# A change to a kernel

A Trainium2 kernel in raw Bass. Each change is traced through the code before it is run; then its result is given, and at the end why.

## The inputs

From the reference program:

~~~python
kernel_name = 'mk_perceiver_d2_seqx_r4_0d64d1'
~~~

The reference program's inputs, by name, type and shape:

~~~text
x: float32 [16, 64, 256]
ctx_1024: float32 [16, 256, 256]
itok_BxS_0_1023: int32 [16, 64]
itok_BxS2_0_2047: int32 [16, 256]
mask_1x1xSxS2_bk0: bool [1, 1, 64, 256]
L0_xattn_Wq: float32 [256, 256]
L0_xattn_bq: float32 [256]
L0_xattn_Wk: float32 [256, 256]
L0_xattn_bk: float32 [256]
L0_xattn_Wv: float32 [256, 256]
L0_xattn_bv: float32 [256]
L0_xattn_Wo: float32 [256, 256]
L0_xattn_bo: float32 [256]
L0_attn_in_proj_w: float32 [768, 256]
L0_attn_out_proj_w: float32 [256, 256]
L0_ffn_w_qkv: float32 [256, 768]
L0_ffn_w_o: float32 [256, 256]
L0_ffn_g1: float32 [256]
L0_ffn_b1: float32 [256]
L0_ffn_wg: float32 [256, 8]
L0_ffn_w1: float32 [8, 256, 1024]
L0_ffn_bb1: float32 [8, 1024]
L0_ffn_w2: float32 [8, 1024, 256]
L0_ffn_bb2: float32 [8, 256]
L0_ffn_g2: float32 [256]
L0_ffn_b2: float32 [256]
L1_xattn_q1_w: float32 [256, 256]
L1_xattn_q2_w: float32 [256, 256]
L1_xattn_kv1_w: float32 [512, 256]
L1_xattn_kv2_w: float32 [512, 256]
L1_xattn_proj_w: float32 [256, 256]
L1_xattn_proj_b: float32 [256]
L1_xattn_norm_w: float32 [256]
L1_xattn_lambda_1: float32 [1, 16, 1, 1]
L1_xattn_lambda_2: float32 [1, 16, 1, 1]
L1_attn_decay_logit: float32 [256]
L1_attn_W: float32 [256, 256]
L1_attn_b: float32 [256]
L1_attn_conv_w: float32 [256, 1, 5]
L1_attn_conv_b: float32 [256]
L1_ffn_W_in: float32 [2040, 256]
L1_ffn_b_in: float32 [2040]
L1_ffn_W_out: float32 [256, 2040]
~~~

## The kernel

This version passes the check below. Parts that the changes do not touch are left out, as marked.

~~~python
from contextlib import ExitStack
import numpy as np
import concourse.bass as bass
from concourse import mybir
F32 = mybir.dt.float32
I32 = mybir.dt.int32
BF16 = mybir.dt.bfloat16
F32R = mybir.dt.float32r
U8 = mybir.dt.uint8
ALU = mybir.AluOpType
ACT = mybir.ActivationFunctionType
X_AXIS = mybir.AxisListType.X
P = 128
B, S, D = 16, 64, 256
SK = 256
N = B * S
# ... lines 17 to 48 left out
for _name, _n in (("ident", P), ("head", HG), ("even", 1), ("odd", 1), ("causal", S), ("cos", S), ("sin", S),
                  ("ones", 1), ("eps", 1), ("half", 2),
# ... lines 51 to 55 left out
def wge(eng, sem, value):
    if not isinstance(value, int) or value > 0:
        eng.wait_ge(sem, value)
# ... lines 59 to 92 left out
class Ring:
# ... lines 94 to 96 left out
    def to_fill(self, pe):
        wge(pe, self.drained, self.fills - len(self.banks) + 1)
# ... lines 99 to 104 left out
def build(nc, a, out):
    ctx = ExitStack()
    with ctx:
# ... lines 108 to 117 left out
        QT = at("QT", 0, [P, C, N])
# ... lines 119 to 135 left out
        qs = at("qs", 32, [P, 4, P])
# ... lines 137 to 150 left out
        rows = sb("rows", [P, len(ROWS), D])
        bb2 = sb("bb2", [E, D])
        maskb = sb("maskb", [P, SK], U8)
        bias_x = sb("bias_x", [P, SK])
        lam = sb("lam", [P, 2 * PAIRS])
        slab_a, slab_w = slab, nc.sbuf_base
        big_a = sb("big_a", [P, 8192])
        slab = nc.sbuf_base
        big_b = sb("big_b", [P, 8192])
        xb_hi = at("xb_hi", 0, [P, 2, C, SLOTS], F32R)
        xb_lo = at("xb_lo", 4, [P, 2, C, SLOTS], F32R)
        gact = at("gact", 8, [P, 2, BANK])
        h_hi = at("h_hi", 12, [P, 2, BANK], F32R)
        h_lo = at("h_lo", 16, [P, 2, BANK], F32R)
        yb = at("yb", 20, [P, 2, 2, D])
        xs = at("xs", 24, [P, 2, 2, D])
        picked = big_b[:, :].rearrange("p (k t d) -> p k t d", k=2, t=2 * TILES)[:, :, 0:TILES, :]
        VT = big_a[:, 0:TILES * D].rearrange("p (t d) -> p t d", t=TILES)
        VH = big_a[:, TILES * D:3 * TILES * D].rearrange("p (t b d) -> p t b d", t=TILES, b=2)
        wraw = big_a[:, :].rearrange("p (s w) -> p s w", s=4)
        ps = ctx.enter_context(nc.psum_tensor("ps", [P, 8, BANK], F32))
        def v(name):
            lo, hi = VEC[name]
            return vec[:, lo:hi]
        def k(name):
            lo, hi = CON[name]
            return con[:, lo:hi]
        ident = k("ident")
        s_in = {n: sem("in_" + n) for n in ("x", "con", "vec", "rows", "mask", "bb2", "wg")}
        s_w = [sem(f"weights_in_{i}") for i in range(2)]
        s_tree_w = sem("tree_weights_in")
        s_tree_b = sem("tree_biases_in")
        s_tree_hi = sem("tree_weights_rounded")
        s_tree_lo = sem("tree_weights_split")
        s_xh = sem("tile_rounded")
        s_th = sem("tree_block_rounded")
        s_out = sem("out_stored")
        s_dve = sem("vector_step")
        s_act = sem("scalar_step")
        s_var = sem("variance_ready")
        s_std = sem("deviation_ready")
        s_xn = sem("normalised_tile")
        s_xt = sem("transposed_block_in_sbuf")
        s_fa, s_da = sem("bank_filled_for_scalar"), sem("bank_drained_by_scalar")
        s_fd, s_dd = sem("bank_filled_for_vector"), sem("bank_drained_by_vector")
        s_w_free = sem("stage_weights_free")
        ringA = Ring(s_fa, s_da, [0, 1, 2, 3])
        ringD = Ring(s_fd, s_dd, [4, 5, 6, 7])
        names = ["l0x", "l0a", "l0f", "l1x"]
        st = {}
        for n in names:
# ... lines 202 to 208 stand in the diff
        s_sel = sem("chosen_experts_ready")
        s_gw = sem("gate_weights_ready")
        s_gwT = sem("gate_weights_transposed")
        s_slot = sem("slots_ready")
        s_blk = sem("blocks_experts_ready")
        s_zero = sem("slots_zeroed")
        s_zmem = sem("zeros_ready")
        s_scat = sem("tokens_scattered")
        s_pick = [sem(f"outputs_picked_{pair}") for pair in range(TILES // 2)]
        s_e_in = [sem(f"expert_weights_in_{i}") for i in range(4)]
        s_b_in = [sem(f"hidden_biases_in_{i}") for i in range(2)]
        s_x_in = [sem(f"block_tokens_in_{i}") for i in range(2)]
        s_xbT = sem("block_tokens_transposed")
        s_xhi = sem("block_tokens_rounded")
        s_xlo = sem("block_tokens_split")
        s_whi = sem("weights_rounded")
        s_wlo = sem("weights_split")
        s_hid = sem("hidden_filled")
        s_gelu = sem("gelu_done")
        s_hhi = sem("hidden_rounded")
        s_h1 = sem("hidden_split")
        s_y = sem("expert_unit_done")
        s_yev = sem("block_output_in_sbuf")
        s_ys = [sem(f"block_output_stored_{b}") for b in range(2)]
        s_ret = sem("retention_ready")
        s_sq = sem("squares_ready")
        s_squares = sem("sums_of_squares_filled")
        s_dk = sem("decays_ready")
        s_norm = sem("rms_ready")
        s_projw = sem("scaled_projection_ready")
        s_xslot = sem("tile_copied")
        s_logit = sem("logits_filled")
        s_lread = sem("logits_read")
        s_silu = sem("silu_done")
        s_path = sem("path_masked")
        s_tt = sem("tree_block_transposed")
        s_tc = sem("tree_block_in_sbuf")
        s_ty = sem("tree_out_filled")
        s_tx = sem("tree_out_added")
        W = {"l0x": weights[:, 0], "l0a": weights[:, 1], "l0f": weights[:, 0], "l1x": weights[:, 1], "l1a": weights[:, 0]}
        WSLOT = {"l0x": (0, 16), "l0a": (1, 16), "l0f": (0, 32), "l1x": (1, 32), "l1a": (0, 48)}
        win = big_a[:, 0:C * WIDTH]
        wout = big_a[:, 4096:4096 + NB * D]
        slab = slab_a
        mt_hi = at("mt_hi", 0, [P, NB, P], F32R)
        mt_lo = at("mt_lo", 8, [P, NB, P], F32R)
        mt = at("mt", 16, [P, NB, P])
        wi_hi = at("wi_hi", 24, [P, C * WIDTH], F32R)
        wo_hi = at("wo_hi", 40, [P, NB * D], F32R)
        bin_b = at("bin_b", 56, [P, WIDTH])
# ... lines 259 to 297 left out
        def convolution(eng, c):
            xt = XT[:, c, :].rearrange("p (b s) -> p b s", s=S)
            y = QT[:, c, :].rearrange("p (b s) -> p b s", s=S)
# ... lines 301 to 311 left out
        def _(sp):
            sp.dma_start(con[:], a["con"]).then_inc(s_in["con"], 16)
            sp.dma_start(X[:], a["x"].rearrange("b s d -> (b s) d").rearrange("(t p) d -> p t d", p=P)).then_inc(s_in["x"], 16)
            sp.dma_start(W["l0x"][:, 0:4], a["w_l0x"].rearrange("p (w c d) -> p w c d", w=4, c=C)).then_inc(s_w[0], 16)
            sp.dma_start(vec[:], a["vec"]).then_inc(s_in["vec"], 16)
            sp.dma_start(maskb[:], a["mask"]).then_inc(s_in["mask"], 16)
            def load_ctx(s, b, sl):
                dst = ctxs[:, sl]
                src = a["ctxT"][b] if isinstance(b, int) else a["ctxT"][bass.ds(b, 1)].rearrange("o p n -> (o p) n")
                sp.dma_start(dst, src.rearrange("p (c n) -> p c n", c=C)).then_inc(s[f"ctx{sl}"], 16)
            def ctx_loop(s):
                def body(i):
                    for sl in range(2):
                        sp.wait_ge(s["ctx_split"], i * 2 + sl + 1)
# ... lines 326 to 328 left out
            def double_values(s):
                sp.wait_ge(s["kv_drained"], 4)
                for half in range(2):
                    for b in range(2):
                        sp.dma_start(VH[half * S:(half + 1) * S, :, b, :], VT[b * S:(b + 1) * S]).then_inc(s["v_doubled"], 16)
            load_ctx(st["l0x"], 0, 0)
            load_ctx(st["l0x"], 1, 1)
            sp.dma_start(rows[:], a["rows"].partition_broadcast(P).rearrange("p (r d) -> p r d", d=D)).then_inc(s_in["rows"], 16)
            sp.dma_start(W["l0a"][:, 0:6], a["w_l0a"].rearrange("p (w c d) -> p w c d", w=6, c=C)).then_inc(s_w[1], 16)
            ctx_loop(st["l0x"])
# ... lines 339 to 343 left out
            sp.dma_start(W["l0f"][:, 0:4], a["w_l0f"].rearrange("p (w c d) -> p w c d", w=4, c=C)).then_inc(s_w[0], 16)
            double_values(st["l0a"])
            sp.wait_ge(s_w_free, 2)
            sp.dma_start(W["l1x"][:, 0:6], a["w_l1x"].rearrange("p (w c d) -> p w c d", w=6, c=C)).then_inc(s_w[1], 16)
            double_values(st["l0f"])
# ... lines 349 to 351 left out
            def load_block(i, b):
                e = sp.value_load(blk[0:1, bass.ds(i * 2 + b, 1)], min_val=0, max_val=E - 1)
                for g in range(2):
                    sl = 2 * b + g
                    wge(sp, s_wlo, i * 4 * CH + (sl - 3) * CH)
                    sp.dma_start(wraw[:, sl, :], a["we"][bass.ds(e * 2 + g, 1)].rearrange("o p n -> (o p) n")).then_inc(s_e_in[sl], 16)
                    if g == 0:
                        if isinstance(i, int) and i == 0 and b == 0:
                            sp.wait_ge(s_scat, 16 * TOP * TILES)
                        wge(sp, s_xbT, i * 2 + b - 1)
                        src = moe_in.rearrange("(b s p) d -> b p s d", s=2, p=P)[bass.ds(i * 2 + b, 1)].rearrange("o p s d -> (o p) s d")
                        sp.dma_start(xs[:, b], src).then_inc(s_x_in[b], 16)
                wge(sp, s_gelu, i * 2 * UB + (b - 1) * UB)
                sp.dma_start(bb1s[:, b, :], a["bb1"][bass.ds(e, 1)].rearrange("o p m -> (o p) m")).then_inc(s_b_in[b], 16)
# ... lines 366 to 370 left out
            load_ctx(st["l1x"], 0, 0)
            load_ctx(st["l1x"], 1, 1)
            ctx_loop(st["l1x"])
            sp.wait_ge(st["l1x"]["kv_filled"], B * 3)
            sp.dma_start(win, a["w_in"]).then_inc(s_tree_w, 16)
            sp.dma_start(wout, a["w_out"]).then_inc(s_tree_w, 16)
            sp.wait_ge(st["l1x"]["p_ready"], B * 4)
# ... lines 378 to 386 left out
        def _(pe):
# ... lines 388 to 422 left out
            def kv_projection(s, maps):
                w, x = (kv_hi, kv_lo), (ctx_hi, ctx_lo)
                def project_kv(i, b, item, at):
                    sl, row = b % 2, KV_ROWS[item]
                    pe.wait_ge(s["ctx_split"], i * 2 + b + 1)
                    wge(pe, s["kv_drained"], at)
# ... lines 429 to 436 left out
                    m.then_inc(s["kv_filled"], 1)
                pe.wait_ge(s["w_split"], 2 * (maps + 1))
# ... lines 439 to 441 left out
            def cross(s, maps, project_kv, lag_ring):
                fills = maps + 1
                def scores(i, u):
                    U, sl, g, hp = i * 8 + u, u // 4 % 2, u // 2 % 2, u % 2
                    pe.wait_ge(s["qm_ready"], i * 4 + u // 2 + 1)
                    pe.wait_ge(s["kv_drained"], (i * 2 + u // 4 + 1) * fills - 1)
                    wge(pe, s["s_read"] if maps == 1 else s["exp_done"], U - lag_ring + 1)
                    for mp in range(maps):
                        bank = (u % lag_ring) * maps + mp
                        for j in range(2):
                            pr = hp * 2 + j
                            lhs = qm[:, sl, mp, g, 2 * pr:2 * pr + 2, :].rearrange("p h s -> p (h s)")
                            m = pe.matmul(ps[:, bank, j * SK:(j + 1) * SK], lhs, kts[:, sl, mp, g, :], start=True, stop=True)
                    m.then_inc(s["s_done"], 1)
                def transposes(i, u):
                    U = i * 8 + u
                    pe.wait_ge(s["p_ready"], U + 1)
                    wge(pe, s["pt_drained"], U - 1)
                    for j in range(2):
                        for half in range(2):
                            m = pe.transpose(ps[:, 4 + u % 2, (j * 2 + half) * P:(j * 2 + half + 1) * P],
                                             p1[:, u % 4, j * SK + half * P:j * SK + (half + 1) * P], ident)
                    m.then_inc(s["pt_filled"], 1)
                def values(i, u):
                    U, sl, g, hp = i * 8 + u, u // 4 % 2, u // 2 % 2, u % 2
                    pe.wait_ge(s["pt_drained"], U + 1)
                    pe.wait_ge(s["kv_drained"], (i * 2 + u // 4 + 1) * fills)
                    if hp == 0:
                        wge(pe, s["o_drained"], i * 4 + u // 2)
                    for j in range(2):
                        pr = hp * 2 + j
                        for half in range(2):
                            m = pe.matmul(ps[32 * pr:32 * pr + 32, 6, 0:P], vs[:, sl, half, g * P + 32 * pr:g * P + 32 * pr + 32],
                                          pts[:, u % 2, (j * 2 + half) * P:(j * 2 + half + 1) * P],
                                          start=(half == 0), stop=(half == 1), tile_position=(0, 32 * pr))
                    m.then_inc(s["pv_done"], 1)
                for u in range(4):
                    scores(0, u)
                transposes(0, 0)
                def body(i):
                    last = isinstance(i, int) and i == B // 2 - 1
                    for u in range(8):
                        if not (last and u + 4 >= 8):
                            scores(i, u + 4)
                        if not (last and u + 1 >= 8):
                            transposes(i, u + 1)
                        values(i, u)
                        for b, item, n in kv_step(maps, u, last):
                            project_kv(i, b, item, i * 2 * fills + n)
                run_pipelined(pe, body, B // 2)
            def self_attention(s, wo):
                def scores(i, u):
# ... lines 494 to 499 stand in the diff
                        m = pe.matmul(ps[b * S:(b + 1) * S, u % 4, :], qs[:, u % 4, b * S:(b + 1) * S],
                                      km[:, u % 2, b].rearrange("p h s -> p (h s)"), start=False, stop=True, tile_position=(0, b * S),
                                      skip_group_check=True)
                    m.then_inc(s["s_done"], 1)
                def transposes(i, u):
                    U = i * 4 + u
                    pe.wait_ge(s["p_ready"], U + 1)
                    wge(pe, s["pt_drained"], U - 1)
                    for pr in range(PAIRS):
                        m = pe.transpose(ps[:, 4 + u % 2, pr * P:(pr + 1) * P], p1[:, u % 4, pr * P:(pr + 1) * P], ident)
                    m.then_inc(s["pt_filled"], 1)
                def values(i, u):
                    U, g = i * 4 + u, u % 2
                    pe.wait_ge(s["pt_drained"], U + 1)
                    pe.wait_ge(s["v_ready"], i * 2 + u // 2 + 1)
                    wge(pe, s["o_drained"], U - 1)
                    for b in range(2):
                        for pr in range(PAIRS):
                            m = pe.matmul(ps[32 * pr:32 * pr + 32, 6 + u % 2, b * S:(b + 1) * S],
                                          vs[:, u // 2 % 2, b, g * P + 32 * pr:g * P + 32 * pr + 32],
                                          pts[:, u % 2, pr * P + b * S:pr * P + (b + 1) * S], start=True, stop=True,
                                          tile_position=(0, 32 * pr))
                    m.then_inc(s["pv_done"], 1)
                def project_out(i, tt):
                    T = i * 2 + tt
                    pe.wait_ge(s["o_drained"], (T + 1) * C)
                    wge(pe, s["proj_drained"], T)
                    for c in range(C):
                        m = pe.matmul(ps[:, 7, P:P + D], AT[:, c, tt % 2 * P:(tt % 2 + 1) * P], wo[:, c, :], start=(c == 0), stop=(c == C - 1))
                    m.then_inc(s["proj_filled"], 1)
                pe.wait_ge(s_mask16, 2)
                for u in range(4):
                    scores(0, u)
                transposes(0, 0)
                n = TILES // 2
                def body(i):
                    last = isinstance(i, int) and i == n - 1
                    for u in range(4):
                        if not last:
                            scores(i, u + 4)
                        if not (last and u + 1 >= 4):
                            transposes(i, u + 1)
                        if u % 2 == 1 and not (isinstance(i, int) and i == 0 and u == 1):
                            project_out(i, u // 2 - 1)
                        values(i, u)
                run_pipelined(pe, body, n)
                project_out(n, -1)
                pe.wait_ge(s["proj_filled"], TILES)
                pe.sem_inc(s_w_free, 1)
            def wait_weights(n):
                pe.wait_ge(s_w[WSLOT[n][0]], WSLOT[n][1])
            pe.wait_ge(s_in["con"], 16)
            wait_weights("l0x")
            w = W["l0x"]
            project_kv = kv_projection(st["l0x"], 1)
# ... lines 555 to 557 left out
            s = st["l0x"]
            pe.wait_ge(s["qk_ready"], 4)
# ... lines 560 to 575 left out
            pe.wait_ge(s["qk_ready"], 2)
            pe.wait_ge(s["kv_drained"], 4)
            self_attention(s, w[:, 5])
            wait_weights("l0f")
            w = W["l0f"]
# ... lines 581 to 585 left out
            s = st["l0f"]
            pe.wait_ge(s["qk_ready"], 8)
# ... lines 588 to 617 left out
            def block_tokens(i, b):
                sl = b % 2
                pe.wait_ge(s_x_in[sl], i * 16 + (b // 2 + 1) * 16)
                wge(pe, s_xlo, i * 2 + b)
# ... lines 622 to 625 left out
            def hidden(i, u):
# ... lines 627 to 631 left out
                wge(pe, s_gelu, i * 2 * UB + u - 3)
# ... lines 633 to 639 left out
            def expert_out(i, u):
                sl, b = u // 2 % 4, u // UB % 2
                pe.wait_ge(s_h1, i * 2 * UB + u + 1)
                if u % UB == 0:
                    wge(pe, s_yev, i * 2 + u // UB - 1)
# ... lines 645 to 668 left out
            wait_weights("l1x")
            w = W["l1x"]
            project_kv = kv_projection(st["l1x"], 2)
# ... lines 672 to 675 left out
            s = st["l1x"]
            pe.wait_ge(s["qk_ready"], 8)
# ... lines 678 to 682 left out
            for t in range(TILES):
                for c in range(C):
                    i = pe.matmul(ps[:, 0, t:t + 1], QT[:, c, t * P:(t + 1) * P], k("ones"), start=(c == 0), stop=(c == C - 1))
# ... lines 686 to 703 left out
            def tree_logits(i):
                pe.wait_ge(s_xslot, i + 1)
                wge(pe, s_lread, i)
# ... lines 707 to 712 left out
            def tree_rest(i, last):
# ... lines 714 to 716 left out
                for q in range(4):
                    wge(pe, s_th, i * 4 + q - 1)
# ... lines 719 to 724 left out
                wge(pe, s_tx, i)
# ... lines 726 to 734 left out
        def _(act):
# ... lines 736 to 779 left out
            def kv_drain(s, maps, bias):
                def drain_kv(b, item, at):
                    sl = b % 2
                    act.wait_ge(s["kv_filled"], at + 1)
# ... lines 784 to 794 left out
            def cross(s, maps, drain_kv):
# ... lines 796 to 810 left out
                def evac(i, u):
                    U = i * 8 + u
                    act.wait_ge(s["pt_filled"], U + 1)
                    wge(act, s["pv_done"], U - 1)
# ... lines 815 to 828 left out
            def self_attention(s):
# ... lines 830 to 833 left out
                def evac(i, u):
                    U = i * 4 + u
                    act.wait_ge(s["pt_filled"], U + 1)
                    wge(act, s["pv_done"], U - 1)
                    act.activation(pts[:, u % 2, :], ps[:, 4 + u % 2, :], ACT.Copy).then_inc(s["pt_drained"], 1)
                def extract(i, u):
                    act.wait_ge(s["pv_done"], i * 4 + u + 1)
                    if u % 2 == 0:
                        wge(act, s["proj_filled"], i * 2 + u // 2 - 1)
# ... lines 843 to 861 left out
            drain_kv = kv_drain(st["l0x"], 1, v("bk"))
            drain_transposed(0)
            for h in range(2):
                drain_transposes(h)
                drain_features(h, QT, st["l0x"]["qk_ready"], v("bq"))
            cross(st["l0x"], 1, drain_kv)
# ... lines 868 to 873 left out
            for h in range(2):
                drain_transposes(h)
                drain_features(h, QT, st["l0f"]["qk_ready"])
                drain_features(h, KT, st["l0f"]["qk_ready"])
                drain_tokens(h, VT, st["l0f"]["kv_drained"])
            self_attention(st["l0f"])
# ... lines 880 to 893 left out
            def gelu(i, u):
                b = u // UB
                act.wait_ge(s_hid, i * 2 * UB + u + 1)
                wge(act, s_h1, i * 2 * UB + u - 1)
# ... lines 898 to 904 left out
            def round_hidden(i, u):
                act.wait_ge(s_gelu, i * 2 * UB + u + 1)
                wge(act, s_y, i * 2 * UB + u - 1)
                act.activation(h_hi[:, u % 2, :], gact[:, u % 2, :], ACT.Copy).then_inc(s_hhi, 1)
            def store_block(i, b):
                sl = b % 2
                act.wait_ge(s_y, (i * 2 + b + 1) * UB)
                if b == 0:
                    wge(act, s_ys[0], i * 16)
                    wge(act, s_ys[1], i * 16)
                act.activation(yb[:, sl].rearrange("p s d -> p (s d)"), ps[:, 4 + sl, :], ACT.Copy).then_inc(s_yev, 1)
                act.wait_ge(s_yev, i * 2 + b + 1)
                dst = moe_out.rearrange("(b s p) d -> b p s d", s=2, p=P)[bass.ds(i * 2 + b, 1)].rearrange("o p s d -> (o p) s d")
# ... lines 918 to 935 left out
            drain_kv = kv_drain(st["l1x"], 2, None)
            deviations(2)
            for h in range(2):
                drain_transposes(h)
                drain_features(h, QT, st["l1x"]["qk_ready"])
                drain_features(h, KT, st["l1x"]["qk_ready"])
            cross(st["l1x"], 2, drain_kv)
            act.wait_ge(s_in["vec"], 16)
            act.activation(dk[:, 0:2], v("decay"), ACT.Exp, scale=-1.0).then_inc(s_norm, 1)
            act.wait_ge(st["l1x"]["o_drained"], B * C)
            act.activation(QT[:], AT[:], ACT.Square).then_inc(s_sq, 1)
# ... lines 947 to 953 left out
            def trees(i):
                act.wait_ge(s_lread, i + 1)
                act.activation(nodes, logit, ACT.Silu).then_inc(s_silu, 1)
                for q in range(4):
                    act.wait_ge(s_tt, i * 4 + q + 1)
                    if q == 0:
                        wge(act, s_ty, i)
# ... lines 961 to 965 left out
        def _(dve):
# ... lines 967 to 1011 left out
            def row(n):
                return rows[:, ROWS.index(n), :].unsqueeze(1).broadcast_to([P, TILES, D])
# ... lines 1014 to 1020 left out
            def cross(s, maps, bias):
                rows3 = lambda x: x.rearrange("p (j n) -> p j n", j=2)
                def mask_scores(i, u):
                    U = i * 8 + u
                    dve.wait_ge(s["s_done"], U + 1)
                    wge(dve, s["exp_done"], U - 3)
                    dve.tensor_tensor(rows3(sm[:, u % 4, :]), rows3(ps[:, u % 4, :]),
                                      bias_x[:].unsqueeze(1).broadcast_to([P, 2, SK]), ALU.add).then_inc(s["s_read"], 1)
                def maxes(i, u):
# ... lines 1030 to 1033 left out
                    else:
                        dve.wait_ge(s["s_done"], U + 1)
# ... lines 1036 to 1060 left out
                        d = p1[:, u % 4, j * SK:(j + 1) * SK]
                        x = dve.scalar_tensor_tensor(out=d, in0=d, scalar=ri[:, u % 2, j:j + 1],
                                                     in1=p2[:, u % 4, j * SK:(j + 1) * SK], op0=ALU.mult, op1=ALU.subtract)
                    x.then_inc(s["p_ready"], 1)
                def extract_even(i, u):
                    dve.wait_ge(s["pv_done"], i * 8 + u + 1)
                    if bias is None:
                        x = dve.tensor_scalar(tmp[:, 0, :], ps[:, 6, 0:S], k("even"), None, ALU.mult)
                    else:
                        g = u // 2 % 2
                        x = dve.tensor_scalar(tmp[:, 0, :], ps[:, 6, 0:S], k("even"), bias[:, g:g + 1], ALU.mult, ALU.add)
                    x.then_inc(s["even_ready"], 1)
                def extract_odd(i, u):
                    g, b = u // 2 % 2, i * 2 + u // 4
                    dve.wait_ge(s["even_ready"], i * 4 + (u + 1) // 2)
                    dve.scalar_tensor_tensor(out=AT[:, g, bass.ds(b * S, S)], in0=ps[:, 6, S:2 * S], scalar=k("odd"), in1=tmp[:, 0, :],
                                             op0=ALU.mult, op1=ALU.add).then_inc(s["o_drained"], 1)
                def step(i, u):
                    top = i * 8 + u + 4 < B * 4 if isinstance(i, int) else True
                    mid = i * 8 + u + 2 < B * 4 and i * 8 + u + 2 >= 0 if isinstance(i, int) else True
                    own = u % 2 == 0 and not (isinstance(i, int) and i * 8 + u <= 0)
                    if mid:
                        sums_inverse(i, u + 2)
                    if own:
                        extract_even(i, u - 1)
                    if maps == 1:
                        if mid:
                            divide(i, u + 2, 0)
                        if own:
                            extract_odd(i, u - 1)
                        if top:
                            mask_scores(i, u + 4)
                        if mid:
                            divide(i, u + 2, 1)
                    else:
                        if mid:
                            divide_second(i, u + 2)
                        if own:
                            extract_odd(i, u - 1)
                        if mid:
                            subtract_second(i, u + 2)
                    if top:
                        maxes(i, u + 4)
                for u in range(-4, 0):
                    step(0, u)
                def body(i):
                    for u in range(8):
                        step(i, u)
                run_pipelined(dve, body, B // 2)
                extract_even(B // 2 - 1, 7)
# ... lines 1111 to 1116 stand in the diff
                def subtract_maxes(i, u):
                    U = i * 4 + u
                    dve.wait_ge(s["max_ready"], U + 1)
                    wge(dve, s["exp_done"], U - 3)
                    dve.tensor_tensor(rows8(sm[:, u % 4, :]), rows8(ps[:, u % 4, :]),
                                      mx[:, u % 4, :].unsqueeze(2).broadcast_to([P, 8, S]), ALU.add).then_inc(s["mx_ready"], 1)
                def sums(i, u):
                    dve.wait_ge(s["exp_done"], i * 4 + u + 1)
                    dve.tensor_reduce(rs[:, u % 4, :], rows8(p1[:, u % 4, :]), X_AXIS, ALU.add).then_inc(s["sum_ready"], 1)
                def sums_inverse(i, u):
                    dve.wait_ge(s["sum_ready"], i * 4 + u + 1)
                    dve.reciprocal(ri[:, u % 2, :], rs[:, u % 4, :]).then_inc(s["ri_ready"], 1)
                def divide(i, u):
                    dve.wait_ge(s["ri_ready"], i * 4 + u + 1)
                    p3 = rows8(p1[:, u % 4, :])
                    dve.tensor_tensor(p3, p3, ri[:, u % 2, :].unsqueeze(2).broadcast_to([P, 8, S]), ALU.mult).then_inc(s["p_ready"], 1)
                def add_projected(i, tt):
                    T = i * 2 + tt
                    dve.wait_ge(s["proj_filled"], T + 1)
                    dve.wait_ge(s["o_drained"], min(T * 2 + 4, TILES * C) if isinstance(T, int) else T * 2 + 4)
                    x = resid[:].rearrange("p t d -> p (t d)")[:, bass.ds(T * D, D)] if not isinstance(T, int) else resid[:, T, :]
                    dve.tensor_tensor(x, ps[:, 7, P:P + D], x, ALU.add).then_inc(s["proj_drained"], 1)
                n = TILES // 2
# ... lines 1140 to 1145 stand in the diff
                        sums_inverse(i, u + 2)
                    if top:
                        maxes(i, u + 4)
                    if mid:
                        divide(i, u + 2)
                    if top:
                        subtract_maxes(i, u + 4)
                    if u % 2 == 0 and not (isinstance(i, int) and i * 4 + u <= 2):
                        add_projected(i, u // 2 - 2)
                for u in range(-4, 0):
                    step(0, u)
                def body(i):
                    for u in range(4):
                        step(i, u)
                run_pipelined(dve, body, n)
                add_projected(n, -2)
                add_projected(n, -1)
                dve.wait_ge(s["proj_drained"], TILES)
            dve.wait_ge(s_in["x"], 16)
            layer_norms((X, XN, None, None, s_xn))
            dve.wait_ge(s_in["con"], 16)
            dve.tensor_copy(mask16[:], k("causal")).then_inc(s_mask16, 1)
            dve.tensor_copy(ident16[:], ident).then_inc(s_mask16, 1)
            dve.wait_ge(s_in["mask"], 16)
            dve.wait_ge(s_in["con"], 16)
            dve.wait_ge(s_in["vec"], 16)
            dve.wait_ge(s_in["rows"], 16)
            link(dve.tensor_scalar(bias_x[:], maskb[:], 1.0, -MASKED, ALU.subtract, ALU.mult))
            dve.wait_ge(s_xn, TILES)
            link(dve.tensor_tensor(X[:], X[:], row("xattn_bo"), ALU.add))
            link(dve.tensor_tensor(lam[:], v("lam1"), v("lam2"), ALU.subtract))
            link(dve.tensor_scalar(lam[:], lam[:], 0.1, None, ALU.add))
            cross(st["l0x"], 1, v("bv"))
            layer_norms((X, XN, add_bank(X), None, s_xn))
            cos = k("cos").unsqueeze(1).broadcast_to([P, BANK // S, S])
            sin = k("sin").unsqueeze(1).broadcast_to([P, BANK // S, S])
            dve.wait_ge(s_xn, 2 * TILES)
            for h in range(2):
                for o in range(C):
                    for dst in (QT, KT):
                        d = dst[:, o, h * BANK:(h + 1) * BANK].rearrange("p (b s) -> p b s", s=S)
                        bank = ringD.to_drain(dve)
                        dve.tensor_tensor(d, ps[:, bank, :].rearrange("p (b s) -> p b s", s=S), cos, ALU.mult).then_inc(s_dd, 1)
                        bank = ringD.to_drain(dve)
                        t3 = sm[:, 0, :].rearrange("p (b s) -> p b s", s=S)
                        dve.tensor_tensor(t3, ps[:, bank, :].rearrange("p (b s) -> p b s", s=S), sin, ALU.mult).then_inc(s_dd, 1)
                        dve.wait_ge(s_dd, ringD.drains)
                        i = dve.tensor_tensor(d, d, t3, ALU.add)
                        if o == C - 1 and dst is KT:
                            i.then_inc(st["l0a"]["qk_ready"], 1)
                            dve.wait_ge(st["l0a"]["qk_ready"], h + 1)
                        else:
                            link(i)
            self_attention(st["l0a"], X)
            layer_norms((X, XN, None, None, s_xn))
            dve.wait_ge(s_xn, 3 * TILES)
            self_attention(st["l0f"], XN)
            layer_norms((XN, XN, None, ("ffn_g1", "ffn_b1"), s_xn))
            bank = ringD.to_drain(dve)
            lg = ps[:, bank, 0:TILES * E].rearrange("p (t e) -> p t e", e=E)
            r0, r1, r2, r3 = (router[:, n] for n in range(4))
            link(dve.tensor_reduce(ri[:, 0, :], lg, X_AXIS, ALU.max))
            dve.tensor_tensor(r0, lg, ri[:, 0, :].unsqueeze(2).broadcast_to([P, TILES, E]), ALU.subtract).then_inc(s_router, 1)
            dve.wait_ge(s_router, 2)
            dve.sem_inc(s_dd, 1)
            link(dve.tensor_reduce(ri[:, 0, :], r1, X_AXIS, ALU.add))
            link(dve.reciprocal(ri[:, 1, :], ri[:, 0, :]))
            link(dve.tensor_tensor(r2, r1, ri[:, 1, :].unsqueeze(2).broadcast_to([P, TILES, E]), ALU.mult))
            mine = r2.unsqueeze(3).broadcast_to([P, TILES, E, E])
            other = r2.unsqueeze(2).broadcast_to([P, TILES, E, E])
            g4 = rk[:, 0, :].rearrange("p (t e j) -> p t e j", t=TILES, e=E)
            e4 = rk[:, 1, :].rearrange("p (t e j) -> p t e j", t=TILES, e=E)
            dve.tensor_tensor(g4, other, mine, ALU.is_gt)
            link(dve.tensor_tensor(e4, other, mine, ALU.is_equal))
            bef = k("before").unsqueeze(1).broadcast_to([P, TILES, E * E])
            e3 = rk[:, 1, :].rearrange("p (t n) -> p t n", t=TILES)
            link(dve.tensor_tensor(e3, e3, bef, ALU.mult))
            link(dve.tensor_tensor(rk[:, 0, :], rk[:, 0, :], rk[:, 1, :], ALU.add))
            link(dve.tensor_reduce(r3, g4, X_AXIS, ALU.add))
            chosen = rt[:, 0, :].rearrange("p (t e) -> p t e", e=E)
            dve.tensor_scalar(chosen, r3, TOP - 0.5, None, ALU.is_lt).then_inc(s_sel, 1)
            dve.wait_ge(s_sel, 1)
            link(dve.tensor_tensor(r3, chosen, r2, ALU.mult))
            link(dve.tensor_reduce(ri[:, 0, :], r3, X_AXIS, ALU.add))
            link(dve.reciprocal(ri[:, 1, :], ri[:, 0, :]))
            dve.tensor_tensor(gw[:], r3, ri[:, 1, :].unsqueeze(2).broadcast_to([P, TILES, E]), ALU.mult).then_inc(s_gw, 1)
            bank = ringD.to_drain(dve)
            rank = ps[:, bank, 0:TILES * E]
            link(dve.memset(off[:, 0, :], 0.0))
            for t in range(TILES):
                link(dve.tensor_tensor(off[:, t + 1, :], off[:, t, :], ps[:, bank, (TILES + t) * E:(TILES + t + 1) * E], ALU.add))
            steps, nb, end, base = N // SLOTS, rb[:, 0, :], rb[:, 1, :], rb[:, 2, :]
            over = rc[:, 0:E * steps].rearrange("p (e j) -> p e j", j=steps)
            link(dve.tensor_tensor(over, off[:, TILES, :].unsqueeze(2).broadcast_to([P, E, steps]),
                                   k("steps").unsqueeze(1).broadcast_to([P, E, steps]), ALU.is_gt))
            link(dve.tensor_reduce(nb, over, X_AXIS, ALU.add))
            link(dve.memset(rb[:, 3, :], 1.0))
            link(dve.tensor_tensor_scan(end, rb[:, 3, :], nb, 0.0, ALU.mult, ALU.add))
            link(dve.tensor_tensor(base, end, nb, ALU.subtract))
            link(dve.tensor_scalar(base, base, float(SLOTS), None, ALU.mult))
            o3 = rt[:, 1, :].rearrange("p (t e) -> p t e", e=E)
            link(dve.tensor_tensor(o3, off[:, 0:TILES, :], base.unsqueeze(1).broadcast_to([P, TILES, E]), ALU.add))
            dve.tensor_tensor(rt[:, 2, :], rank, rt[:, 1, :], ALU.add).then_inc(s_dd, 1)
            dve.wait_ge(s_dd, ringD.drains)
            picks = ((ALU.min, FAR), (ALU.max, 0.0))
            keys = [rt[:, 3 + n, :] for n in range(TOP)]
            for n, (op, far) in enumerate(picks):
                i = dve.scalar_tensor_tensor(out=keys[n], in0=rt[:, 2, :], scalar=-far, in1=rt[:, 0, :], op0=ALU.add, op1=ALU.mult)
            link(i)
            for n, (op, far) in enumerate(picks):
# ... lines 1256 to 1262 left out
            link(dve.tensor_tensor(bl, k("blocks").unsqueeze(2).broadcast_to([P, NBLK, E]),
                                   end.unsqueeze(1).broadcast_to([P, NBLK, E]), ALU.is_ge))
# ... lines 1265 to 1268 left out
            for n in range(TOP):
                link(dve.tensor_tensor(own, keys[n].rearrange("p (t e) -> p t e", e=E),
                                       slotf[:, n, :].unsqueeze(2).broadcast_to([P, TILES, E]), ALU.is_equal))
# ... lines 1272 to 1320 left out
            cross(st["l1x"], 2, None)
            dve.wait_ge(s_w[1], 32)
            for c in range(C):
                wp = W["l1x"][:, 5, c, :]
# ... lines 1325 to 1360 left out
            for h in range(2):
                for o in range(C):
                    bank = ringD.to_drain(dve)
                    i = dve.tensor_tensor(AT[:, o, h * BANK:(h + 1) * BANK], ps[:, bank, :], QT[:, o, h * BANK:(h + 1) * BANK], ALU.add)
# ... lines 1365 to 1372 left out
            def split_tile(i):
                wge(dve, s_logit, i)
                dve.tensor_tensor(xslot[:], XT[:, :, bass.ds(i * P, P)], k("ones").unsqueeze(2).broadcast_to([P, C, P]), ALU.mult).then_inc(s_xh, 1)
                dve.wait_ge(s_xh, i * 2 + 1)
                dve.tensor_tensor(x_hi[:], xslot[:], k("ones").unsqueeze(2).broadcast_to([P, C, P]), ALU.mult).then_inc(s_xh, 1)
                dve.wait_ge(s_xh, i * 2 + 2)
                dve.tensor_tensor(x_lo[:], xslot[:], x_hi[:].bitcast(F32), ALU.subtract).then_inc(s_xslot, 1)
            def trees(i):
                dve.wait_ge(s_logit, i + 1)
                wge(dve, s_silu, i)
# ... lines 1383 to 1401 left out
            def add_trees(i):
                dve.wait_ge(s_ty, i + 1)
                xt = X[:].rearrange("p t d -> p (t d)")[:, bass.ds(i * D, D)]
                dve.tensor_tensor(xt, ps[:, 6, 0:D], xt, ALU.add).then_inc(s_tx, 1)
            dve.wait_ge(s_xt, 7 * TILES // 2)
            split_tile(0)
            run_pipelined(dve, trees, TILES, chain)
            add_trees(TILES - 1)
        @block.gpsimd
        def _(pool):
            head = k("head").unsqueeze(2).broadcast_to([P, HG, S])
            def queries(src, off):
                return src[:, bass.ds(off, S)].unsqueeze(1).broadcast_to([P, HG, S])
            def split_ctx(s, i, b):
                sl = b % 2
                pool.wait_ge(s[f"ctx{sl}"], (i + b // 2) * 16 + 16)
                wge(pool, s["kv_filled"], (i * 2 + b - 1) * s["fills"])
                pool.tensor_tensor(ctx_hi[:, sl].rearrange("p c n -> p (c n)"), ctxs[:, sl].rearrange("p c n -> p (c n)"),
                                   k("ones").broadcast_to([P, C * SK]), ALU.mult).then_inc(s["ctx_rounded"], 1)
                pool.wait_ge(s["ctx_rounded"], i * 2 + b + 1)
                pool.tensor_tensor(ctx_lo[:, sl], ctxs[:, sl], ctx_hi[:, sl].bitcast(F32), ALU.subtract).then_inc(s["ctx_split"], 1)
            def split_projections(s, w, maps):
                for n in range(maps + 1):
                    pool.tensor_tensor(kv_hi[:, n].rearrange("p c d -> p (c d)"), w[:, n].rearrange("p c d -> p (c d)"),
                                       k("ones").broadcast_to([P, C * D]), ALU.mult).then_inc(s["w_split"], 1)
                for n in range(maps + 1):
                    pool.wait_ge(s["w_split"], n + 1)
                    pool.tensor_tensor(kv_lo[:, n], w[:, n], kv_hi[:, n].bitcast(F32), ALU.subtract).then_inc(s["w_split"], 1)
                s["fills"] = maps + 1
                for b in range(2):
                    split_ctx(s, 0, b)
            def mask_cross(s, maps):
                pool.wait_ge(s["qk_ready"], 2 * maps)
                def body(i):
                    for sl in range(2):
                        wge(pool, s["s_done"], i * 8 + 4 * (sl - 1))
                        for g in range(C):
                            for mp in range(maps):
                                src = (QT, KT)[mp][:, g, :]
                                x = pool.tensor_tensor(qm[:, sl, mp, g], queries(src, (i * 2 + sl) * S), head, ALU.mult)
                            x.then_inc(s["qm_ready"], 1)
                        if not (isinstance(i, int) and (i * 2 + sl == 0 or i * 2 + sl == B - 1)):
                            split_ctx(s, i, sl + 1)
                    if isinstance(i, int) and i == 0:
                        pool.wait_ge(s["qk_ready"], 4 * maps)
                run_pipelined(pool, body, B // 2)
            def mask_self(s, ready):
                pool.wait_ge(s["qk_ready"], ready // 2)
                half = k("half").unsqueeze(1).unsqueeze(3).broadcast_to([P, 2 * D // (2 * HD), 2, HD])
                def tile_values(i, tu):
                    wge(pool, s["pv_done"], i * 4 + tu * 2 - 2)
                    src = VH.rearrange("p t b d -> p (t b d)")[:, bass.ds(i * (4 * D) + tu * 2 * D, 2 * D)]
                    pool.tensor_tensor(vs[:, tu % 2].rearrange("p b (j n d) -> p (b j) n d", n=2, d=HD),
                                       src.rearrange("p (j n d) -> p j n d", n=2, d=HD), half, ALU.mult).then_inc(s["v_ready"], 1)
                def body(i):
# ... lines 1457 to 1463 stand in the diff
                            if isinstance(i, int) and i == 0 and u == 3:
                                pool.wait_ge(s["v_doubled"], 4 * 16)
                            tile_values(i, u // 2 - 1)
                    if isinstance(i, int) and i == 0:
                        pool.wait_ge(s["qk_ready"], ready)
                run_pipelined(pool, body, TILES // 2)
                tile_values(TILES // 2, -1)
            pool.memset(big_b[:, 0:NSLOT // P * D], 0.0).then_inc(s_zmem, 1)
            pool.wait_ge(s_in["con"], 16)
            pool.wait_ge(s_w[0], 16)
            split_projections(st["l0x"], W["l0x"][:, 1:3], 1)
            mask_cross(st["l0x"], 1)
            mask_self(st["l0a"], 2)
            mask_self(st["l0f"], 8)
            pool.wait_ge(s_slot, 1)
            pool.wait_ge(s_zero, 16)
            for n in range(TOP):
                for t in range(TILES):
                    pool.indirect_dma_start(moe_in, bass.IndirectOffsetOnAxis(slot[:, n, t:t + 1], 0), XN[:, t, :], None).then_inc(s_scat, 16)
            def round_weights(i, g):
                pool.wait_ge(s_e_in[g], i * 16 + 16)
                wge(pool, s_y, i * 2 * UB + 2 * (g - 3))
                for n in range(CH):
                    cols = slice(n * WG // CH, (n + 1) * WG // CH)
                    pool.tensor_tensor(w_hi[:, g, cols], wraw[:, g, cols], k("ones").broadcast_to([P, WG // CH]), ALU.mult).then_inc(s_whi, 1)
            def rounds(i):
                for g in range(4):
                    if left(i, 2 * g):
                        round_weights(i, g)
            run_blocks(pool, rounds)
            pool.wait_ge(s_wlo, CH * 2 * NBLK)
            pool.wait_ge(s_w[1], 32)
            split_projections(st["l1x"], W["l1x"][:, 2:5], 2)
            pool.wait_ge(s_ys[0], 16 * ((NBLK + 1) // 2))
            pool.wait_ge(s_ys[1], 16 * (NBLK // 2))
            for t in range(TILES):
                for n in range(TOP):
                    pool.indirect_dma_start(picked[:, n, t, :], None, moe_out, bass.IndirectOffsetOnAxis(slot[:, n, t:t + 1], 0)).then_inc(s_pick[t // 2], 16)
            mask_cross(st["l1x"], 2)
            pool.wait_ge(st["l1x"]["o_drained"], B * C)
            pool.wait_ge(s_tree_w, 32)
            for r, (raw, hi, lo) in enumerate(((win, wi_hi, wi_lo), (wout, wo_hi, wo_lo))):
                w = raw.shape[1] // CH
                for n in range(CH):
                    cols = slice(n * w, (n + 1) * w)
                    pool.tensor_tensor(hi[:, cols], raw[:, cols], k("ones").broadcast_to([P, w]), ALU.mult).then_inc(s_tree_hi, 1)
                for n in range(CH):
                    cols = slice(n * w, (n + 1) * w)
                    pool.wait_ge(s_tree_hi, r * CH + n + 1)
                    pool.tensor_tensor(lo[:, cols], raw[:, cols], hi[:, cols].bitcast(F32), ALU.subtract).then_inc(s_tree_lo, 1)
            def split_nodes(i):
                for q in range(4):
                    pool.wait_ge(s_th, i * 4 + q + 1)
                    if q == 0:
                        wge(pool, s_ty, i)
# ... lines 1519 to 1526 left out
def _constants():
# ... lines 1528 to 1541 left out
    put("ones", 1.0)
# ... lines 1543 to 1548 left out
    put("before", np.broadcast_to((np.arange(E)[None, :] < np.arange(E)[:, None]).reshape(1, -1), (P, E * E)))
    return con
def kernel(**inputs):
# ... lines 1552 to 1558 left out
    def pair_rows(v):
        return np.concatenate([np.broadcast_to(v.reshape(-1)[n::2], (P // 2, H // 2)) for n in range(2)], 0)
# ... lines 1561 to 1599 left out
~~~

## The check

Each version is built for the chip and then run in the instruction-level simulator with its race detector on. The run must end, and the outputs must be finite and agree with the reference within bounds. A version can fail by a data race, a semaphore race, a deadlock, NaN or inf, wrong values, a read of memory that it has not written, or a refusal by the build. The simulator fills memory that was never written with NaN and refuses most reads of bytes that still belong to an earlier tile.

## Change 1, to the kernel above

~~~diff
--- before.py
+++ after.py
@@ -202,7 +202,7 @@
             st[n] = {m: sem(f"{n}_{m}") for m in (
                 "qk_ready", "qm_ready", "s_done", "mx_ready", "exp_done", "p_ready", "pt_filled", "pt_drained",
                 "pv_done", "o_drained", "kv_drained", "ri_ready")
-                + (("kv_filled", "ctx0", "ctx1", "even_ready", "ctx_rounded", "ctx_split", "w_split") if n in ("l0x", "l1x") else ("v_ready", "v_doubled", "max_ready", "sum_ready", "proj_filled", "proj_drained"))
+                + (("kv_filled", "ctx0", "ctx1", "even_ready", "ctx_rounded", "ctx_split", "w_split") if n in ("l0x", "l1x") else ("v_ready", "v_doubled", "max_ready", "sum_ready", "qs_ready", "proj_filled", "proj_drained"))
                 + {"l0x": ("s_read",), "l1x": ("p2_ready",)}.get(n, ())}
         s_mask16 = sem("causal_mask_ready")
         s_router = sem("router_ready")
@@ -494,6 +494,7 @@
                     U = i * 4 + u
                     pe.wait_ge(s["qm_ready"], U + 1)
                     wge(pe, s["mx_ready"], U - 3)
+                    pe.wait_ge(s["qs_ready"], U + 1)
                     pe.matmul(ps[:, u % 4, :].rearrange("p (h s) -> p h s", s=S), ident16[:], mask16[:].unsqueeze(1).broadcast_to([P, BANK // S, S]),
                               start=True, stop=False, skip_group_check=True)
                     for b in range(2):
@@ -1111,6 +1112,10 @@
                 extract_odd(B // 2 - 1, 7)
             def self_attention(s, resid):
                 rows8 = lambda x: x.rearrange("p (j n) -> p j n", j=8)
+                def copy_queries(i, u):
+                    wge(dve, s["s_done"], i * 4 + u - 3)
+                    dve.tensor_tensor(qs[:, u % 4, :], QT[:, u % 2, bass.ds((i * 2 + u // 2) * P, P)],
+                                      k("ones").broadcast_to([P, P]), ALU.mult).then_inc(s["qs_ready"], 1)
                 def maxes(i, u):
                     dve.wait_ge(s["s_done"], i * 4 + u + 1)
                     dve.tensor_reduce(mx[:, u % 4, :], rows8(ps[:, u % 4, :]), X_AXIS, ALU.max, negate=True).then_inc(s["max_ready"], 1)
@@ -1140,6 +1145,8 @@
                 def step(i, u):
                     top = i * 4 + u + 4 < n * 4 if isinstance(i, int) else True
                     mid = 0 <= i * 4 + u + 2 < n * 4 if isinstance(i, int) else True
+                    if top:
+                        copy_queries(i, u + 4)
                     if mid:
                         sums(i, u + 2)
                     if mid:
@@ -1457,7 +1464,6 @@
                     for u in range(4):
                         wge(pool, s["s_done"], i * 4 + u - 1)
                         here = bass.ds((i * 2 + u // 2) * P, P)
-                        pool.tensor_tensor(qs[:, u % 4, :], QT[:, u % 2, here], k("ones").broadcast_to([P, P]), ALU.mult)
                         pool.tensor_tensor(km[:, u % 2], KT[:, u % 2, here].rearrange("p (b s) -> p b s", b=2).unsqueeze(2).broadcast_to([P, 2, HG, S]),
                                            head.unsqueeze(1).broadcast_to([P, 2, HG, S]), ALU.mult).then_inc(s["qm_ready"], 1)
                         if u % 2 == 1 and not (isinstance(i, int) and i == 0 and u == 1):
~~~

### Trace

1. The hunks in order.
   - Hunk 1 adds the name "qs_ready" to the semaphores of "l0a" and "l0f", so two more semaphores.
   - Hunk 2 adds `pe.wait_ge(s["qs_ready"], U + 1)` in the PE `scores` of `self_attention`.
   - Hunk 3 defines `copy_queries` on the Vector engine: reads `QT` and "ones", writes `qs[:, u % 4, :]`, increments "qs_ready".
   - Hunk 4 calls it at the head of `step` under `top`.
   - Hunk 5 removes the Pool copy into `qs`; the Pool `km` product with its "qm_ready" increment stays.

2. Semaphores and names. Question: does any user of "qs_ready" lack the name? `self_attention` is called only with `st["l0a"]` and `st["l0f"]`, and the else branch of the tuple serves those two. Printed tuples give 20 names each for l0x and l1x and now 19 each for l0a and l0f. The other printed semaphores number about ninety, so the total is under the 256 on the core, of which some are reserved. No collision appears.

3. Operand legality. `qs[:, u % 4, :]` is [128, 128], the `QT` slice is [128, 128], and "ones" broadcasts to [128, 128]. All start at partition 0 in SBUF, so both inputs start in one quadrant. The same expression was legal in shape on Pool. "con" was awaited by the Vector engine with `dve.wait_ge(s_in["con"], 16)`. Nothing is refused here.

4. Can the new waits form a cycle? The first steps are u = -4..-1 at i = 0.
   - `copy_queries(0, 0)` asks for s_done >= -3, which `wge` drops; qs_ready becomes 1. PE `scores(0, 0)` needs qs_ready 1 and qm_ready 1, then gives s_done 1, which `maxes(0, 0)` needs.
   - Units 1, 2, 3 likewise ask for -2, -1, 0: no wait.
   - Step (0, 0) copies unit 4 and asks for s_done >= 1, already met by `maxes(0, 0)`.
   - A middle trip, i = 2, u = 1: unit 13 asks for s_done >= 10, and `maxes` of unit 12 has already needed 13.
   - `n` is TILES // 2 = 4, so the last unit is 15 at i = 3, u = -1 + 0 relative, that is step (2, 3): it asks for s_done >= 12. In trip 3 `top` is false.

   Sixteen increments meet a highest PE wait of 16. No cycle.

5. Reuse of a `qs` slot. Unit 4 overwrites slot 0, last read by the matmuls of unit 0. The matmul carrying s_done is the last of that unit, and the Trainium skill says matmuls complete in program order, so s_done >= 1 covers the reads. The write is then read after qs_ready >= 5. This direction is closed by `wge(dve, s["s_done"], i * 4 + u - 3)`.

6. The other side of the copy: who writes `QT`, and does the Vector engine wait for it? For "l0a" the Vector engine writes `QT` itself in the rotary loop. After each half it runs `dve.wait_ge(st["l0a"]["qk_ready"], h + 1)`, and this ends at 2, after both halves; earlier adds go through `link`, whose body is left out, but they are followed on the in-order queue by the awaited last add. All of `QT` is covered for l0a, so the copies there read finished data.

7. For "l0f" the writer is another engine. The Activation queue runs `drain_features(h, QT, st["l0f"]["qk_ready"])` for h = 0, 1, then the same for `KT`. Pool guards its reads with `pool.wait_ge(s["qk_ready"], ready // 2)`, which is 4, and with 8 after trip 0. The removed copy sat under those waits. The Vector queue at this point holds `layer_norms(...)`, `dve.wait_ge(s_xn, 3 * TILES)` and then `self_attention(st["l0f"], XN)`. Its first instruction is `copy_queries(0, 0)`, reading `QT[:, 0, 0:128]`.

8. Does any wait order that read after the Activation write? The s_done wait is dropped for units 0 to 3. s_xn only says that the normalised tiles exist; those tiles must still be transposed and projected by PE and drained by Activation before `QT` holds l0f queries. Copying unit 0 therefore reads bytes that Activation writes later, with nothing between them. Unit 1 reads `QT[:, 1, 0:128]` only after `maxes(0, 0)`, whose s_done 1 needs qm_ready 1, and Pool gives that after qk_ready 4, so unit 1 is ordered behind the first half. The second half is indirect too: units 8 on read columns 512 and up; copying unit 8 waits for s_done >= 5, and Pool passes its wait for 8 before the unit 4 `km`. So unit 0 is the open one.

9. Consequence. Activation's write of `QT` half 0 and the Vector read of it are unordered; the bytes read are most likely l0a's rotated queries, finite and stale, so values would be wrong as well.

10. Weighing. Names, shapes, counts and slot reuse close. The unguarded read of `QT` by `copy_queries(0, 0)` in l0f exists on every schedule, since no printed wait in the Vector stream concerns qk_ready of l0f. The race detector would meet it before the output comparison. The forecast is a data race on `QT` between Activation and Vector, with wrong values as the consequence behind it.

Verdict before the run: it fails with a data race (chance of passing: 4 in 100).

### Result

The version failed with a data race.

~~~text
RaceCondition: Single-core race (core 0)
WRITE(QT_49) without proper synchronization with prior op READ(QT_49) which is DVE instruction #607, but this WRITE is only synchronized with DVE instructions through #600.
Prior Instruction I-6342 : DVE TensorTensor wait:S[normalised_tile]>=24 out=[dt.float32@qs_61_set:[[512, 128], [1, 128]]] in=[dt.float32@QT_49_set:[[2048, 128], [1, 128]], dt.float32@con_set+330:[[673, 128], [0, 128]]] op=AluOpType.mult  update:S[l0f_qs_ready]++1
Current Instruction I-4588 : ACT Activation wait:S[bank_filled_for_scalar]>=19 out=[dt.float32@QT_49_set:[[2048, 128], [1, 512]]] in=[dt.float32@ps_set+1024:[[4096, 128], [1, 512]], 0, 1, 0] func=ActivationFunctionType.Copy  update:S[bank_drained_by_scalar]++1
~~~

## Trying a fix

Steps 7 and 8 found this: DVE #607 is `copy_queries(0, 0)` of l0f, guarded only by normalised_tile>=24, and I-4588 is the Activation drain writing `QT_49`. The Vector engine needs "qk_ready" at 8 before `self_attention`; l0a, counting only to 2, already has its wait.

~~~diff
--- before.py
+++ after.py
@@ -1207,4 +1207,5 @@
             layer_norms((X, XN, None, None, s_xn))
             dve.wait_ge(s_xn, 3 * TILES)
+            dve.wait_ge(st["l0f"]["qk_ready"], 8)
             self_attention(st["l0f"], XN)
             layer_norms((XN, XN, None, ("ffn_g1", "ffn_b1"), s_xn))
~~~

The count 8 is what PE and Pool already await for l0f, so every Activation write of both halves of `QT` precedes the copies. Those drains need no printed Vector work that stands behind this wait, so a cycle is unlikely. The remaining risk is a hidden overlap of `qs` with a left-out buffer, now that Vector writes it; PE reads and the "s_done" waits appear to order that as before. Chance of passing: 91 in 100.

The patched version passed the check.

The pass confirms that the wait orders the copy, by the check alone, as the patched version was not run on a chip. It cures the fault. "Needs "qk_ready" at 8" is false: PE already waits for 8 before `self_attention`, so only `copy_queries(0, 0)` was open, and 4 would likely do. Its overlap with the later drains is given up. Which writes 8 covers is a guess at `drain_features`, left out.

## Why change 1 failed

The deciding rule is in the Trainium skill's overview: engines run in parallel and synchronize only through semaphores. Before the change the Pool waits for "qk_ready", 4 and then 8, protected the copy; they did not move with it to the Vector queue. A chip would be harmed too, because the copy can take the bytes from before the l0f queries. Wrong values from that are likely; not run.

The trace in hindsight. Steps 7 and 8 decided it.

Step 2 is false in "about ninety": the printed semaphores outside `st` come to 77, taking `TILES` as 8 from 24 = 3 * 8. With 20 + 20 + 19 + 19 the sum is 155, still under the 256 on the core, of which some are reserved.

Step 6 does not need the left-out body of `link`: it rests on the awaited last add, which stands behind the earlier rotary adds on the in-order queue. Step 7 is false in the order of the drains: the loop runs `drain_features` on `QT` and then on `KT` within each h, not `QT` for both halves first. Step 8 takes a count of 4 as the first half, which fits the code's order, so the verdict is unchanged. That count goes through `drain_features`, whose body is also left out. The step also passes over `pe.wait_ge(s["qk_ready"], 8)` on PE, which by itself orders unit 1 and the later units.

The race report settles that unit 0's read is unordered, and the pass of the patched version shows no second fault behind it. Step 9's wrong values remain likely; the failing run stopped at the race.

To carry over. When a copy moves from one engine to another, list the waits that stood before it on the old queue and look for each on the new one, or for another chain of waits that gives the same order, in every call of the shared function, since the buffer may have a different writer in each.
